# A change to a kernel

A Trainium2 kernel in raw Bass. Each change is traced through the code before it is run; then its result is given, and at the end why.

## The inputs

From the reference program:

~~~python
kernel_name = 'mk_conv_preact_d2_conv_nchw128_r2_985831'
~~~

The reference program's inputs, by name, type and shape:

~~~text
x: float32 [16, 64, 64, 64]
L0_conv_w_in: float32 [128, 64]
L0_conv_b_in: float32 [128]
L0_conv_kg_w1: float32 [128, 128]
L0_conv_kg_b1: float32 [128]
L0_conv_kg_w2: float32 [1152, 128]
L0_conv_kg_b2: float32 [1152]
L0_conv_w_out: float32 [64, 128]
L0_conv_b_out: float32 [64]
L1_conv_w_off: float32 [18, 64, 3, 3]
L1_conv_b_off: float32 [18]
L1_conv_w_mask: float32 [9, 64, 3, 3]
L1_conv_b_mask: float32 [9]
L1_conv_w_def: float32 [64, 64, 3, 3]
L1_conv_w_1x1: float32 [64, 91, 1, 1]
L1_conv_b_1x1: float32 [64]
L1_conv_bn_gamma: float32 [64]
L1_conv_bn_beta: float32 [64]
L1_conv_bn_mean: float32 [64]
L1_conv_bn_var: float32 [64]
~~~

## The kernel

This version passes the check below. Parts that the changes do not touch are left out, as marked.

~~~python
from contextlib import ExitStack
import concourse.bass as bass
from concourse import mybir
F32 = mybir.dt.float32
I32 = mybir.dt.int32
ALU = mybir.AluOpType
ACT = mybir.ActivationFunctionType
B, C, H, W = 16, 64, 64, 64
HID = 2 * C
PIX = H * W
KK = 9
CH = 512
NCH = PIX // CH
ROWS = CH // W
TILES = CH // 128
NT = PIX // 128
PW = W + 2
TR = H + 1
REC = 2 * C
OM = 41
MROW = 32
# ... lines 22 to 39 left out
    for units, step in plan:
# ... lines 41 to 49 left out
MEAN, VAR, POOL, UNITS, KERN = 400, 401, 402, 403, 404
MATH_STEPS = 17
REC_SLOT = 32 * NCH // 2
def build(nc, ins, out):
# ... lines 54 to 57 left out
    with ExitStack() as ctx:
# ... lines 59 to 62 left out
        def sem(name):
            return ctx.enter_context(nc.semaphore(name))
        ident = sb("ident", [128, 128])
        pair2 = sb("pair2", [128, 128])
        grid = sb("grid", [128, NT, 2 * KK])
        base = sb("base", [128, B])
        w_in = sb("w_in", [128, HID])
        w_out = sb("w_out", [HID, 2 * C])
        kg_w1 = sb("kg_w1", [HID, HID])
        kg_w2 = sb("kg_w2", [HID, KK, HID])
# ... lines 73 to 76 left out
        b_1x1 = sb("b_1x1", [C, 1])
        kg_b2 = sb("kg_b2", [HID, KK])
        w_tap = sb("w_tap", [128, KK, C])
        eps_c = sb("eps_c", [128, 1])
        half_c = sb("half_c", [128, 1])
        one_c = sb("one_c", [128, 1])
        half_bom = sb("half_bom", [OM, 1])
        bn_scale = sb("bn_scale", [C, 1])
        bn_shift = sb("bn_shift", [C, 1])
        bn_tmp = sb("bn_tmp", [C, 1])
        stat0 = sb("stat0", [128, NCH, 6])
        aggr0 = sb("aggr0", [128, 2])
        dev0 = sb("dev0", [128, 1])
        sq0 = sb("sq0", [128, 1])
        std0 = sb("std0", [128, 1])
        pooled = sb("pooled", [128, 1])
        hcx = sb("hcx", [128, 1])
# ... lines 94 to 97 left out
        mr0 = sb("mr0", [128, 2])
        kb = sb("kb", [128, KK])
        diag = sb("diag", [128, PE_TAPS, 128])
        yc = sb("yc", [128, 2, CH])
        uc = sb("uc", [128, 2, CH])
# ... lines 103 to 115 left out
        px = sb("px", [128, NT, OM])
        pt = sb("pt", [128, NT, 2 * KK])
        fl = sb("fl", [128, NT, 2 * KK])
        w0 = sb("w0", [128, NT, 2 * KK])
        ti = sb("ti", [128, NT, 2 * KK], I32)
        cat = sb("cat", [128, 2, PIX])
        idx = sb("idx", [128, 2 * NCH, KK, TILES], I32)
        wgt = sb("wgt", [128, 2 * NCH, KK, TILES, 4])
        w_def = wgt[:, :, :, :, :].rearrange("p g k t d -> p (g k t d)")[0:C, 0:KK * HID].rearrange("p (k o) -> p k o", k=KK)
        ixu = sb("ixu", [128, KK, TILES], I32)
# ... lines 126 to 131 stand in the diff
        yo_ps = ps("yo_ps")
        tr_ps = ps("tr_ps")
        om_ps = ps("om_ps")
        ms_ps = ps("ms_ps")
        weights_in = sem("weights_in")
        cleared = sem("cleared")
        border_out = sem("border_out")
        set_chain = sem("set_chain")
        set_dve, set_pe, set_act = sem("set_dve"), sem("set_pe"), sem("set_act")
        tick_pe, tick_act, tick_dve, tick_pool = sem("tick_pe"), sem("tick_act"), sem("tick_dve"), sem("tick_pool")
        x_in = [sem("x_in_lower"), sem("x_in_upper")]
        x_stat_done, kernel_dve, kernel_pe, kernel_act = sem("x_stat_done"), sem("kernel_dve"), sem("kernel_pe"), sem("kernel_act")
        n0_done, xh_mm, xh_done = sem("n0_done"), sem("xh_mm"), sem("xh_done")
        conv, taps_mm = sem("conv"), sem("taps_mm")
        clip, mished = sem("clip"), sem("mished")
        exp_done, ln_done, tanh_done = sem("exp_done"), sem("ln_done"), sem("tanh_done")
        yo_mm, x1_done, st_done = sem("yo_mm"), sem("x1_done"), sem("st_done")
        gn_dve, gn_pe, gn_act = sem("gn_dve"), sem("gn_pe"), sem("gn_act")
        np_done = sem("np_done")
        stg_done, tr_mm, rec_done = sem("stg_done"), sem("tr_mm"), sem("rec_done")
        rec_out = [sem("rec_out0"), sem("rec_out1")]
# ... lines 153 to 159 stand in the diff
        zs_done, th_done, mul_done, oc_done, oc_out = (sem("zs_done"), sem("th_done"), sem("mul_done"),
                                                       sem("oc_done"), sem("oc_out"))
        tick = {"pe": tick_pe, "act": tick_act, "dve": tick_dve, "pool": tick_pool}
        def held(eng, who, s, v):
            eng.wait_ge(s, v)
            eng.sem_inc(tick[who], 1)
        WEIGHTS = {
# ... lines 167 to 171 left out
        }
        ALL_WEIGHTS = 16 * len(WEIGHTS)
        b_in, kg_b1, b_out = vec[:, 0:1], vec[:, 1:2], vec[:, 2:3]
        b_om, gamma, beta = vec[0:OM, 3:4], vec[0:C, 4:5], vec[0:C, 5:6]
# ... lines 176 to 181 stand in the diff
        @block.sync
        def _(sp):
            sp.sem_inc(rec_out[0], 32)
            sp.sem_inc(rec_out[1], 32)
            sp.sem_inc(last_out, 16)
            sp.sem_inc(oc_out, 16)
            def load_x(n, h):
                if not isinstance(n, int) or n > 0:
                    sp.wait_ge(x_in[h], n * 16)
                sp.dma_start(xb[C * h:C * h + C, n % 2, :], x[n, :, :] if isinstance(n, int) else x[bass.ds(n, 1), :, :].rearrange("o c p -> (o c) p")).then_inc(x_in[h], 16)
            def store_last(n):
                sp.wait_ge(last_rec, n + 1)
                sp.dma_start(table[bass.ds((n % 2) * TR + H, 1), 1:1 + W, :].rearrange("o x d -> (o x) d"), rec_l[:, :]).then_inc(last_out, 16)
# ... lines 195 to 249 left out
        def _(pool):
# ... lines 251 to 254 left out
            def image(b):
# ... lines 256 to 258 left out
                with pool.Fori(0, NCH) as g:
                    for k in range(KK):
                        held(pool, "pool", ixu_done, (b * NCH + g) * KK + (k + 1))
                        for t in range(TILES):
                            pool.indirect_dma_start(gat[:, k, t * 2 * REC:(t + 1) * 2 * REC], None, table_rows,
                                                    bass.IndirectOffsetOnAxis(ixu[:, k, t:t + 1], 0)).then_inc(gathered[k], 16)
# ... lines 265 to 267 left out
        def _(pe):
            pe.sem_inc(xh_mm, 2)
            pe.sem_inc(yo_mm, 2)
            pe.sem_inc(tr_mm, 2)
            pe.sem_inc(px_mm, 2)
            pe.sem_inc(z_mm, 3)
            pe.wait_ge(weights_in, ALL_WEIGHTS)
            for k in range(KK):
                m = pe.matmul(tap_ps[k // 8][:, (k % 8) * C:(k % 8 + 1) * C], w_def[:, k, :], w_1x1a[:, :], start=True, stop=True)
            m.then_inc(set_pe, 1)
# ... lines 278 to 297 stand in the diff
                held(pe, "pe", rec_done, n * NCH + 1)
                held(pe, "pe", om_act, n * NCH + 2)
                for j in range(2):
                    q = n * NCH + s * 2 + j
                    pe.wait_ge(n0_done, q + 2)
                    held(pe, "pe", xh_done, q + 1)
                    pe.matmul((xh_ps, yo_ps)[j][:, :], w_in[C:, :], n0[C:, j, :], start=True, stop=True).then_inc(xh_mm, 1)
            def taps(n, s, j):
                held(pe, "pe", xh_done, n * NCH + (NCH + 2))
                held(pe, "pe", kernel_dve, n * KERNEL_STEPS + KERNEL_STEPS)
                held(pe, "pe", conv, (n * NCH + s * 2) * CONV_STEPS + 1)
                for k in range(PE_TAPS):
# ... lines 310 to 321 stand in the diff
            def group_var(n):
                pe.wait_ge(gn_dve, n * GN_STEPS + 4)
                pe.matmul(ms_ps[:, 1:2], pair2[:, :], sq1[:, :], start=True, stop=True).then_inc(gn_pe, 1)
            def last_row(n):
                held(pe, "pe", last_stg, n + 1)
                pe.transpose(ms_ps[0:W, 128:128 + REC], stg_l[:, :], ident[:, :]).then_inc(last_mm, 1)
                held(pe, "pe", last_rec, n + 1)
            def to_table(n, s):
                q0 = n * NCH + s * 2
                for j in range(2):
                    pe.wait_ge(stg_done, q0 + (j + 1))
                    pe.wait_ge(rec_done, q0 + 1)
                    for t in range(TILES):
                        m = pe.transpose((tr_ps, xh_ps)[j][:, t * 128:(t + 1) * 128], stg[:, j, t * 128:(t + 1) * 128], ident[:, :])
                    m.then_inc(tr_mm, 1)
            def offsets(n, c, j):
                held(pe, "pe", om_act, n * NCH + c + 1)
                for i in range(6):
                    m = pe.matmul((om_ps, yo_ps)[j][0:OM, :], w_om[:, i, :], inner(np1, 0, 128, c * ROWS + 2 * (i // 3), i % 3),
                                  start=(i == 0), stop=(i == 5))
                m.then_inc(om_mm, 1)
# ... lines 343 to 369 left out
            x_mean(0)
            x_var(0)
            x_norm(0)
            hidden_units(0)
# ... lines 374 to 391 stand in the diff
                         "last_row": lambda b, g, i: last_row(b + 1), "to_table": lambda b, g, i: to_table(b + 1, i),
                         "offsets": lambda b, g, i: offsets(b + 1, i, i % 2), "to_pixels": lambda b, g, i: to_pixels(b + 1, i)} if more else {}
                if further:
                    steps["hidden"] = lambda b, g, i: hidden(b + 2, i)
# ... lines 396 to 399 left out
                    steps["kernels"] = lambda b, g, i: kernels(b + 2)
                group(b, 0, PLAN_FIRST, sample, steps)
                with pe.Fori(1, 4) as g:
                    group(b, g, PLAN_BLOCK0, sample, steps)
# ... lines 404 to 414 stand in the diff
                image(b, True, True)
            image(B - 2, True, False)
            image(B - 1, False, False)
        @block.scalar
        def _(act):
            act.sem_inc(xh_done, 2)
            act.sem_inc(px_done, 1)
            act.sem_inc(tap_done, 2)
            act.sem_inc(zs_done, 1)
            act.sem_inc(rec_done, 1)
            act.sem_inc(om_act, 2)
            act.wait_ge(weights_in, ALL_WEIGHTS)
            act.wait_ge(cleared, 6)
# ... lines 428 to 458 stand in the diff
            def last_row(n):
                act.wait_ge(np_done, n * 2 + 2)
                act.activation(stg_l[:, :], np1[:, H, 1:1 + W], ACT.Copy).then_inc(last_stg, 1)
                act.wait_ge(last_mm, n + 1)
                act.wait_ge(last_out, n * 16 + 16)
                act.activation(rec_l[:, :], ms_ps[0:W, 128:128 + REC], ACT.Copy).then_inc(last_rec, 1)
            def stage(n, s):
                for j in range(2):
                    held(act, "act", tr_mm, n * NCH + s * 2 + (j + 1))
                    act.activation(stg[:, j, :].rearrange("p (r w) -> p r w", r=ROWS), inner(np1, 0, 128, (s * 2 + j) * ROWS, 1), ACT.Copy).then_inc(stg_done, 1)
            def to_table(n, s):
                for j in range(2):
                    act.wait_ge(tr_mm, n * NCH + s * 2 + (j + 3))
                    act.wait_ge(rec_out[j], (n * (NCH // 2) + s) * 32 + 32)
                    act.activation(rec[:, j, :, :].rearrange("p t d -> p (t d)"), (tr_ps, xh_ps)[j][:, :], ACT.Copy).then_inc(rec_done, 1)
            def offsets(n, c, j):
                q = n * NCH + c
# ... lines 476 to 481 stand in the diff
                act.activation(omc[MROW:OM, j, :], omc[MROW:OM, j, :], ACT.Identity, bias=half_c[MROW:OM, :], scale=0.5).then_inc(om_done, 1)
            def to_pixels(n, s):
                q0 = n * NCH + s * 2
                held(act, "act", om_done, q0 + 2)
                act.activation(cat[0:OM, n % 2, bass.ds(s * (2 * CH), 2 * CH)], omc[:, :, :].rearrange("p j c -> p (j c)"), ACT.Copy).then_inc(cat_done, 2)
                held(act, "act", px_mm, q0 + 4)
                act.activation(px[:, bass.ds(s * (2 * TILES), 2 * TILES), :],
                               ms_ps[:, 0:2 * TILES * OM].rearrange("p (t o) -> p t o", o=OM), ACT.Copy).then_inc(px_done, 2)
            def sample(b, g, lo=0, hi=KK, indices=1):
# ... lines 491 to 494 left out
                for k in range(lo, hi):
# ... lines 496 to 498 left out
                    if indices:
                        act.activation(ixu[:, k, :], idx[:, bass.ds((q + 1) % (2 * NCH), 1), k, :].rearrange("p o t -> p (o t)"), ACT.Copy).then_inc(ixu_done, 1)
# ... lines 501 to 504 left out
                act.activation(zs[:, :], z_ps[0:C, :], ACT.Identity, bias=bn_shift[:, :], scale=bn_scale[:, :]).then_inc(zs_done, 1)
                act.wait_ge(zs_done, q + 2)
                act.activation(th[:, :], zs[:, :], ACT.Tanh, scale=0.5).then_inc(th_done, 1)
# ... lines 508 to 510 left out
                sample(b, g, lo, hi, 0)
            x_var(0)
            x_norm(0)
# ... lines 514 to 535 stand in the diff
                         "stage": lambda b, g, i: stage(b + 1, i), "to_table": lambda b, g, i: to_table(b + 1, i),
                         "offsets": lambda b, g, i: offsets(b + 1, i, i % 2), "to_pixels": lambda b, g, i: to_pixels(b + 1, i)} if more else {}
                if further:
                    steps["hidden"] = lambda b, g, i: hidden(b + 2, i)
                    steps["x_var"] = lambda b, g, i: x_var(b + 2)
                    steps["x_norm"] = lambda b, g, i: x_norm(b + 2)
                    steps["hidden_units"] = lambda b, g, i: hidden_units(b + 2)
                group(b, 0, PLAN_FIRST, sample, steps)
                with act.Fori(1, 4) as g:
                    group(b, g, PLAN_BLOCK0, sample, steps)
# ... lines 546 to 554 stand in the diff
                image(b, True, True)
            image(B - 2, True, False)
            image(B - 1, False, False)
        @block.vector
        def _(dve):
            dve.sem_inc(x1_done, 1)
            dve.sem_inc(oc_done, 1)
            dve.sem_inc(conv, 1)
            dve.sem_inc(n0_done, 1)
# ... lines 564 to 588 stand in the diff
                    held(dve, "dve", xh_mm, q + 1)
                    dve.tensor_scalar(n0[C:, j, :], xb[C:, n % 2, span(s * 2 + j)], mr0[C:, 0:1], mr0[C:, 1:2],
                                      ALU.subtract, ALU.mult).then_inc(n0_done, 1)
            def x_stats(n, s):
                held(dve, "dve", x_in[1], n * 16 + 16)
                for j in range(2):
                    dve.bn_stats(stat0[C:, bass.ds(s * 2 + j, 1), :].rearrange("p o s -> p (o s)"), xb[C:, n % 2, span(s * 2 + j)]).then_inc(x_stat_done, 1)
            def x_mean(n):
                held(dve, "dve", x_stat_done, n * NCH + NCH)
                dve.bn_aggr(aggr0[C:, :], stat0[C:, :, :].rearrange("p c s -> p (c s)")).then_inc(kernel_dve, 1)
# ... lines 599 to 606 stand in the diff
                done = n * KERNEL_STEPS
                dve.wait_ge(kernel_act, n * 3 + 1)
                dve.reciprocal(mr0[C:, 1:2], std0[C:, :]).then_inc(kernel_dve, 1)
                held(dve, "dve", kernel_dve, done + 5)
                dve.tensor_tensor(dev0[C:, :], dev0[C:, :], mr0[C:, 1:2], ALU.mult).then_inc(kernel_dve, 1)
# ... lines 612 to 628 stand in the diff
                            so_far = (tr_ps, om_ps)[j][:, :].rearrange("p (r w) -> p r w", r=ROWS)
                        else:
                            dve.wait_ge(conv, q0 * CONV_STEPS + (2 * (k - PE_TAPS) + j))
                            so_far = acc
                        dve.scalar_tensor_tensor(acc, src, kb[:, k:k + 1], so_far, ALU.mult, ALU.add).then_inc(conv, 1)
# ... lines 634 to 646 stand in the diff
                    q = n * NCH + s * 2 + j
                    own = xb[:, n % 2, span(s * 2 + j)]
                    held(dve, "dve", yo_mm, q + 3)
                    dve.scalar_tensor_tensor(own, (xh_ps, yo_ps)[j][:, :], b_out, own, ALU.add, ALU.add).then_inc(x1_done, 1)
                    held(dve, "dve", x1_done, q + 2)
                    dve.bn_stats(stat1[:, bass.ds(s * 2 + j, 1), :].rearrange("p o s -> p (o s)"), own).then_inc(st_done, 1)
# ... lines 653 to 655 left out
            def group_var(n):
                dve.wait_ge(gn_pe, n * 2 + 1)
                dve.tensor_copy(gmean1[:, :], ms_ps[:, 0:1]).then_inc(gn_dve, 1)
                dve.tensor_tensor(dev1[:, :], aggr1[:, 0:1], ms_ps[:, 0:1], ALU.subtract).then_inc(gn_dve, 1)
                dve.wait_ge(gn_dve, n * GN_STEPS + 3)
                dve.scalar_tensor_tensor(sq1[:, :], dev1[:, :], dev1[:, :], aggr1[:, 1:2], ALU.mult, ALU.add).then_inc(gn_dve, 1)
            def normalise(n, half):
                if half == 0:
                    dve.wait_ge(gn_act, n + 1)
                    dve.reciprocal(rstd1[:, :], std1[:, :]).then_inc(gn_dve, 1)
                    held(dve, "dve", gn_dve, n * GN_STEPS + 5)
                lo, r0 = half * C, 1 - half
# ... lines 668 to 703 stand in the diff
                    held(dve, "dve", math, b * MATH_STEPS + MATH_STEPS)
                for k in range(lo, hi):
                    patch = gat[:, k, :].rearrange("p (n c) -> p n c", c=C)
                    wk = wgt[:, bass.ds(q % (2 * NCH), 1), k, :, :].rearrange("p o t d -> p (o t d)")
                    dve.wait_ge(gathered[k], q * (16 * TILES) + 16 * TILES)
                    dve.tensor_tensor(patch, patch, wk.unsqueeze(2).to_broadcast([128, TILES * 4, C]), ALU.mult).then_inc(scaled, 1)
            def finish(b, g):
                q = b * NCH + g
                dve.wait_ge(th_done, q + 1)
                dve.scalar_tensor_tensor(th[:, :], th[:, :], 1.0, zs[:, :], ALU.add, ALU.mult).then_inc(mul_done, 1)
                dve.wait_ge(mul_done, q + 1)
                held(dve, "dve", oc_out, q * 16 + 16)
                dve.scalar_tensor_tensor(oc[:, :], th[:, :], 0.5, xb[0:C, b % 2, span(g)], ALU.mult, ALU.add).then_inc(oc_done, 1)
# ... lines 717 to 732 stand in the diff
            for half in range(2):
# ... lines 734 to 741 stand in the diff
                         "residual": lambda b, g, i: residual(b + 1, g), "group_mean": lambda b, g, i: group_mean(b + 1),
                         "group_var": lambda b, g, i: group_var(b + 1), "normalise": lambda b, g, i: normalise(b + 1, i),
                         "points": lambda b, g, i: points(b + 1, i)} if more else {}
# ... lines 745 to 753 left out
                with dve.Fori(1, 4) as g:
                    group(b, g, PLAN_BLOCK0, sample, steps)
                group(b, 4, PLAN_NORM, sample, steps)
# ... lines 757 to 767 stand in the diff
            image(B - 2, True, False)
            image(B - 1, False, False)
def kernel(**inputs):
# ... lines 771 to 781 left out
    grid = np.zeros((128, NT, 2 * KK), np.float32)
# ... lines 783 to 786 left out
    arrays["w_in"] = np.ascontiguousarray(np.tile(get("L0_conv_w_in").T, (2, 1)))
    arrays["w_out"] = np.tile(get("L0_conv_w_out").T, (1, 2))
# ... lines 789 to 824 left out
~~~

## The check

Each version is built for the chip and then run in the instruction-level simulator with its race detector on. The run must end, and the outputs must be finite and agree with the reference within bounds. A version can fail by a data race, a semaphore race, a deadlock, NaN or inf, wrong values, a read of memory that it has not written, or a refusal by the build. The simulator fills memory that was never written with NaN and refuses most reads of bytes that still belong to an earlier tile.

## Change 1, to the kernel above

~~~diff
--- before.py
+++ after.py
@@ -126,6 +126,7 @@
         gat = sb("gat", [128, KK, TILES * 2 * REC])
         val = sb("val", [128, 3, CH])
         oc = sb("oc", [C, CH])
+        work = [(yc, uc), tuple(gat[:, i, :].rearrange("p (j c) -> p j c", j=2) for i in range(2))]
         tap_ps = [ps("tap_ps0"), ps("tap_ps1")]
         z_ps = ps("z_ps")
         xh_ps = ps("xh_ps")
@@ -153,7 +154,7 @@
         last_stg, last_mm, last_rec, last_out = sem("last_stg"), sem("last_mm"), sem("last_rec"), sem("last_out")
         om_mm, om_act, om_done, cat_done = sem("om_mm"), sem("om_act"), sem("om_done"), sem("cat_done")
         px_mm, px_done = sem("px_mm"), sem("px_done")
-        math = sem("math")
+        math, first_math = sem("math"), sem("first_math")
         ixu_done = sem("ixu_done")
         gathered = [sem(f"gathered{k}") for k in range(KK)]
         scaled, tap_mm, tap_done, z_mm = sem("scaled"), sem("tap_mm"), sem("tap_done"), sem("z_mm")
@@ -176,6 +177,8 @@
         bn_mean, bn_var = vec[0:C, 6:7], vec[0:C, 7:8]
         def span(c):
             return bass.ds(c * CH, CH)
+        def steps_ps(n):
+            return z_ps if isinstance(n, int) and n == 1 else ms_ps
         def inner(buf, lo, hi, r0, c0):
             return buf[lo:hi, bass.ds(r0, ROWS), c0:c0 + W]
         block = ctx.enter_context(nc.Block())
@@ -278,20 +281,20 @@
             pe.wait_ge(set_dve, 1)
             def x_mean(n):
                 pe.wait_ge(kernel_dve, n * KERNEL_STEPS + 1)
-                pe.matmul(ms_ps[:, MEAN:MEAN + 1], pair2[C:, :], aggr0[C:, 0:1], start=True, stop=True).then_inc(kernel_pe, 1)
+                pe.matmul(steps_ps(n)[:, MEAN:MEAN + 1], pair2[C:, :], aggr0[C:, 0:1], start=True, stop=True).then_inc(kernel_pe, 1)
             def x_var(n):
                 pe.wait_ge(kernel_dve, n * KERNEL_STEPS + 4)
-                pe.matmul(ms_ps[:, VAR:VAR + 1], pair2[C:, :], sq0[C:, :], start=True, stop=True).then_inc(kernel_pe, 1)
+                pe.matmul(steps_ps(n)[:, VAR:VAR + 1], pair2[C:, :], sq0[C:, :], start=True, stop=True).then_inc(kernel_pe, 1)
             def x_norm(n):
                 pe.wait_ge(kernel_dve, n * KERNEL_STEPS + 6)
-                pe.matmul(ms_ps[:, POOL:POOL + 1], w_in[C:, :], dev0[C:, :], start=True, stop=True).then_inc(kernel_pe, 1)
+                pe.matmul(steps_ps(n)[:, POOL:POOL + 1], w_in[C:, :], dev0[C:, :], start=True, stop=True).then_inc(kernel_pe, 1)
             def hidden_units(n):
                 pe.wait_ge(kernel_act, n * 3 + 2)
-                pe.matmul(ms_ps[:, UNITS:UNITS + 1], kg_w1[:, :], pooled[:, :], start=True, stop=True).then_inc(kernel_pe, 1)
+                pe.matmul(steps_ps(n)[:, UNITS:UNITS + 1], kg_w1[:, :], pooled[:, :], start=True, stop=True).then_inc(kernel_pe, 1)
             def kernels(n):
                 pe.wait_ge(kernel_act, n * 3 + 3)
                 for k in range(KK):
-                    m = pe.matmul(ms_ps[:, KERN + k:KERN + k + 1], kg_w2[:, k, :], hcx[:, :], start=True, stop=True)
+                    m = pe.matmul(steps_ps(n)[:, KERN + k:KERN + k + 1], kg_w2[:, k, :], hcx[:, :], start=True, stop=True)
                 m.then_inc(kernel_pe, 1)
             def hidden(n, s):
                 held(pe, "pe", x1_done, n * NCH + 1)
@@ -310,12 +313,12 @@
                     m = pe.matmul((tr_ps, om_ps)[j][:, :], diag[:, k, :], inner(xh, 0, 128, (s * 2 + j) * ROWS + k // 3, k % 3),
                                   start=(k == 0), stop=(k == PE_TAPS - 1))
                 m.then_inc(taps_mm, 1)
-            def project(n, s):
+            def project(n, s, buf=0):
                 for j in range(2):
                     q = n * NCH + s * 2 + j
                     pe.wait_ge(mished, q + 1)
                     pe.wait_ge(x1_done, n * NCH + s * 2 + 1)
-                    pe.matmul((xh_ps, yo_ps)[j][:, :], w_out[:, :], uc[:, j, :], start=True, stop=True).then_inc(yo_mm, 1)
+                    pe.matmul((xh_ps, yo_ps)[j][:, :], w_out[:, :], work[buf][1][:, j, :], start=True, stop=True).then_inc(yo_mm, 1)
             def group_mean(n):
                 pe.wait_ge(gn_dve, n * GN_STEPS + 1)
                 pe.matmul(ms_ps[:, 0:1], pair2[:, :], aggr1[:, 0:1], start=True, stop=True).then_inc(gn_pe, 1)
@@ -374,18 +377,32 @@
             kernels(0)
             for s in range(NCH // 2):
                 hidden(0, s)
-            with pe.Fori(0, NCH // 2) as s:
-                for j in range(2):
-                    taps(0, s, j)
-                project(0, s)
+            for s in range(NCH // 2 + 1):
+                for j in range(2):
+                    if s < NCH // 2:
+                        taps(0, s, j)
+                if s > 0:
+                    project(0, s - 1, (s - 1) % 2)
             group_mean(0)
             group_var(0)
             last_row(0)
-            with pe.Fori(0, NCH // 2) as s:
-                to_table(0, s)
-                offsets(0, s * 2, 0)
-                offsets(0, s * 2 + 1, 1)
+            to_table(0, 0)
+            for s in range(NCH // 2):
+                for j in range(2):
+                    offsets(0, s * 2 + j, j)
+                if s == 0:
+                    to_table(0, 1)
                 to_pixels(0, s)
+                if s == 0:
+                    to_table(0, 2)
+                    to_table(0, 3)
+                    x_mean(1)
+                if s == 1:
+                    x_var(1)
+                if s == 2:
+                    x_norm(1)
+                    hidden_units(1)
+                    kernels(1)
             def image(b, more, further):
                 steps = {"taps": lambda b, g, i: taps(b + 1, g, i), "project": lambda b, g, i: project(b + 1, g),
                          "group_mean": lambda b, g, i: group_mean(b + 1), "group_var": lambda b, g, i: group_var(b + 1),
@@ -404,11 +421,6 @@
                 group(b, 4, PLAN_NORM, sample, steps)
                 for i in range(3):
                     group(b, 5 + i, PLAN_PREPARE[i], sample, steps)
-            x_mean(1)
-            x_var(1)
-            x_norm(1)
-            hidden_units(1)
-            kernels(1)
             for s in range(NCH // 2):
                 hidden(1, s)
             with pe.Fori(0, B - 2) as b:
@@ -428,31 +440,34 @@
             act.activation(bn_tmp[:, :], bn_var, ACT.Sqrt, bias=eps_c[0:C, :]).then_inc(set_act, 1)
             def x_var(n):
                 act.wait_ge(kernel_pe, n * 5 + 2)
-                act.activation(std0[:, :], ms_ps[:, VAR:VAR + 1], ACT.Sqrt, bias=eps_c[:, :]).then_inc(kernel_act, 1)
+                act.activation(std0[:, :], steps_ps(n)[:, VAR:VAR + 1], ACT.Sqrt, bias=eps_c[:, :]).then_inc(kernel_act, 1)
             def x_norm(n):
                 act.wait_ge(kernel_pe, n * 5 + 3)
-                act.activation(pooled[:, :], ms_ps[:, POOL:POOL + 1], ACT.Identity, bias=b_in).then_inc(kernel_act, 1)
+                act.activation(pooled[:, :], steps_ps(n)[:, POOL:POOL + 1], ACT.Identity, bias=b_in).then_inc(kernel_act, 1)
             def hidden_units(n):
                 act.wait_ge(kernel_pe, n * 5 + 4)
-                act.activation(hcx[:, :], ms_ps[:, UNITS:UNITS + 1], ACT.Relu, bias=kg_b1).then_inc(kernel_act, 1)
+                act.activation(hcx[:, :], steps_ps(n)[:, UNITS:UNITS + 1], ACT.Relu, bias=kg_b1).then_inc(kernel_act, 1)
             def hidden(n, s):
                 held(act, "act", conv, n * (NCH * CONV_STEPS) + 1)
                 for j in range(2):
                     held(act, "act", xh_mm, n * NCH + s * 2 + (j + 3))
                     act.activation(inner(xh, 0, 128, (s * 2 + j) * ROWS + 1, 1), (xh_ps, yo_ps)[j][:, :].rearrange("p (r w) -> p r w", r=ROWS),
                                    ACT.Identity, bias=b_in).then_inc(xh_done, 1)
-            def exp(n, s):
+            def exp(n, s, buf=0):
+                u = work[buf][1]
                 for j in range(2):
                     act.wait_ge(clip, n * NCH + s * 2 + (j + 1))
-                    act.activation(uc[:, j, :], uc[:, j, :], ACT.Exp).then_inc(exp_done, 1)
-            def ln(n, s):
+                    act.activation(u[:, j, :], u[:, j, :], ACT.Exp).then_inc(exp_done, 1)
+            def ln(n, s, buf=0):
+                u = work[buf][1]
                 for j in range(2):
                     act.wait_ge(exp_done, n * NCH + s * 2 + (j + 1))
-                    act.activation(uc[:, j, :], uc[:, j, :], ACT.Ln, bias=one_c[:, :]).then_inc(ln_done, 1)
-            def tanh(n, s):
+                    act.activation(u[:, j, :], u[:, j, :], ACT.Ln, bias=one_c[:, :]).then_inc(ln_done, 1)
+            def tanh(n, s, buf=0):
+                u = work[buf][1]
                 for j in range(2):
                     act.wait_ge(ln_done, n * NCH + s * 2 + (j + 1))
-                    act.activation(uc[:, j, :], uc[:, j, :], ACT.Tanh).then_inc(tanh_done, 1)
+                    act.activation(u[:, j, :], u[:, j, :], ACT.Tanh).then_inc(tanh_done, 1)
             def group_var(n):
                 act.wait_ge(gn_pe, n * 2 + 2)
                 act.activation(std1[:, :], ms_ps[:, 1:2], ACT.Sqrt, bias=eps_c[:, :]).then_inc(gn_act, 1)
@@ -476,6 +491,8 @@
                 bank = (om_ps, yo_ps)[j]
                 act.wait_ge(om_mm, q + 1)
                 act.wait_ge(px_mm, q + 1)
+                if not isinstance(n, int) or c > 1:
+                    act.wait_ge(cat_done, q - j)
                 act.activation(omc[0:MROW, j, :], bank[0:MROW, :], ACT.Identity, bias=b_om[0:MROW, :])
                 act.activation(omc[MROW:OM, j, :], bank[MROW:OM, :], ACT.Tanh, bias=half_bom[MROW:OM, :], scale=0.5).then_inc(om_act, 1)
                 act.wait_ge(om_act, q + 3)
@@ -514,22 +531,35 @@
             hidden_units(0)
             for s in range(NCH // 2):
                 hidden(0, s)
-            with act.Fori(0, NCH // 2) as s:
-                exp(0, s)
-                ln(0, s)
-                tanh(0, s)
+            for s in range(NCH // 2):
+                exp(0, s, s % 2)
+                ln(0, s, s % 2)
+                tanh(0, s, s % 2)
             act.wait_ge(set_dve, 2)
             group_var(0)
             last_row(0)
-            with act.Fori(0, NCH // 2) as s:
-                stage(0, s)
-                to_table(0, s)
-                offsets(0, s * 2, 0)
-                offsets(0, s * 2 + 1, 1)
+            stage(0, 0)
+            to_table(0, 0)
+            for s in range(NCH // 2):
+                if s == 0:
+                    stage(0, 1)
+                for j in range(2):
+                    offsets(0, s * 2 + j, j)
+                if s == 0:
+                    to_table(0, 1)
                 to_pixels(0, s)
-            act.wait_ge(math, MATH_STEPS)
-            for k in range(KK):
-                act.activation(ixu[:, k, :], idx[:, 0, k, :], ACT.Copy).then_inc(ixu_done, 1)
+                if s == 0:
+                    for i in (2, 3):
+                        stage(0, i)
+                        to_table(0, i)
+                    act.wait_ge(first_math, MATH_STEPS)
+                    for k in range(KK):
+                        act.activation(ixu[:, k, :], idx[:, 0, k, :], ACT.Copy).then_inc(ixu_done, 1)
+                if s == 1:
+                    x_var(1)
+                if s == 2:
+                    x_norm(1)
+                    hidden_units(1)
             def image(b, more, further):
                 steps = {"exp": lambda b, g, i: exp(b + 1, g), "ln": lambda b, g, i: ln(b + 1, g), "tanh": lambda b, g, i: tanh(b + 1, g),
                          "group_var": lambda b, g, i: group_var(b + 1), "last_row": lambda b, g, i: last_row(b + 1),
@@ -546,9 +576,6 @@
                 group(b, 4, PLAN_NORM, sample, steps)
                 for i in range(3):
                     group(b, 5 + i, PLAN_PREPARE[i], (sample, sample, sample_last if more else sample_end)[i], steps)
-            x_var(1)
-            x_norm(1)
-            hidden_units(1)
             for s in range(NCH // 2):
                 hidden(1, s)
             with act.Fori(0, B - 2) as b:
@@ -564,25 +591,6 @@
             dve.memset(eps_c[:, :], EPS).then_inc(cleared, 1)
             dve.memset(half_c[:, :], 0.5).then_inc(cleared, 1)
             dve.memset(one_c[:, :], 1.0).then_inc(cleared, 1)
-            step = [0]
-            chain = set_chain
-            def then(inst):
-                step[0] += 1
-                inst.then_inc(chain, 1)
-                dve.wait_ge(chain, step[0])
-            dve.wait_ge(weights_in, ALL_WEIGHTS)
-            dve.wait_ge(set_pe, 1)
-            then(dve.tensor_copy(w_tap[:, 0:8, :].rearrange("p k c -> p (k c)"), tap_ps[0][:, :]))
-            then(dve.tensor_copy(w_tap[:, 8, :], tap_ps[1][:, 0:C]))
-            dve.sem_inc(set_dve, 1)
-            dve.wait_ge(set_act, 1)
-            then(dve.reciprocal(bn_scale[:, :], bn_tmp[:, :]))
-            then(dve.tensor_tensor(bn_scale[:, :], bn_scale[:, :], gamma, ALU.mult))
-            then(dve.tensor_tensor(bn_shift[:, :], b_1x1[:, :], bn_mean, ALU.subtract))
-            then(dve.tensor_tensor(bn_shift[:, :], bn_shift[:, :], bn_scale[:, :], ALU.mult))
-            then(dve.tensor_tensor(bn_shift[:, :], bn_shift[:, :], beta, ALU.add))
-            then(dve.tensor_scalar(half_bom[:, :], b_om, 0.5, None, ALU.mult))
-            dve.sem_inc(set_dve, 1)
             def hidden(n, s):
                 for j in range(2):
                     q = n * NCH + s * 2 + j
@@ -599,8 +607,8 @@
             def x_var(n):
                 done = n * KERNEL_STEPS
                 dve.wait_ge(kernel_pe, n * 5 + 1)
-                dve.tensor_copy(mr0[C:, 0:1], ms_ps[C:, MEAN:MEAN + 1]).then_inc(kernel_dve, 1)
-                dve.tensor_tensor(dev0[C:, :], aggr0[C:, 0:1], ms_ps[C:, MEAN:MEAN + 1], ALU.subtract).then_inc(kernel_dve, 1)
+                dve.tensor_copy(mr0[C:, 0:1], steps_ps(n)[C:, MEAN:MEAN + 1]).then_inc(kernel_dve, 1)
+                dve.tensor_tensor(dev0[C:, :], aggr0[C:, 0:1], steps_ps(n)[C:, MEAN:MEAN + 1], ALU.subtract).then_inc(kernel_dve, 1)
                 dve.wait_ge(kernel_dve, done + 3)
                 dve.scalar_tensor_tensor(sq0[C:, :], dev0[C:, :], dev0[C:, :], aggr0[C:, 1:2], ALU.mult, ALU.add).then_inc(kernel_dve, 1)
             def x_norm(n):
@@ -612,17 +620,17 @@
             def kernels(n):
                 done = n * KERNEL_STEPS
                 dve.wait_ge(kernel_pe, n * 5 + 5)
-                dve.tensor_tensor(kb[:, :], ms_ps[:, KERN:KERN + KK], kg_b2[:, :], ALU.add).then_inc(kernel_dve, 1)
+                dve.tensor_tensor(kb[:, :], steps_ps(n)[:, KERN:KERN + KK], kg_b2[:, :], ALU.add).then_inc(kernel_dve, 1)
                 held(dve, "dve", kernel_dve, done + 7)
                 for k in range(PE_TAPS):
                     dve.tensor_scalar(diag[:, k, :], ident[:, :], kb[:, k:k + 1], None, ALU.mult).then_inc(kernel_dve, 1)
-            def convolve(n, s, row):
+            def convolve(n, s, row, buf=0):
                 if row == 1:
                     held(dve, "dve", xh_done, n * NCH + (NCH + 2))
                 q0 = n * NCH + s * 2
                 for k in range(3 * row, 3 * row + 3):
                     for j in range(2):
-                        acc = yc[:, j, :].rearrange("p (r w) -> p r w", r=ROWS)
+                        acc = work[buf][0][:, j, :].rearrange("p (r w) -> p r w", r=ROWS)
                         src = inner(xh, 0, 128, (s * 2 + j) * ROWS + k // 3, k % 3)
                         if k == PE_TAPS:
                             dve.wait_ge(taps_mm, q0 + (j + 1))
@@ -634,13 +642,16 @@
                 if row < 2:
                     return
                 for j in range(2):
-                    dve.wait_ge(yo_mm, q0 + (j + 1))
+                    if not isinstance(n, int) or n > 0:
+                        dve.wait_ge(yo_mm, q0 + (j + 1))
+                    elif s > 1:
+                        dve.wait_ge(yo_mm, q0 + (j - 1))
                     dve.wait_ge(conv, q0 * CONV_STEPS + (2 * CONV_STEPS + j))
-                    dve.tensor_scalar(uc[:, j, :], yc[:, j, :], 20.0, None, ALU.min).then_inc(clip, 1)
-            def project(n, s):
+                    dve.tensor_scalar(work[buf][1][:, j, :], work[buf][0][:, j, :], 20.0, None, ALU.min).then_inc(clip, 1)
+            def project(n, s, buf=0):
                 for j in range(2):
                     dve.wait_ge(tanh_done, n * NCH + s * 2 + (j + 1))
-                    dve.tensor_tensor(uc[:, j, :], uc[:, j, :], yc[:, j, :], ALU.mult).then_inc(mished, 1)
+                    dve.tensor_tensor(work[buf][1][:, j, :], work[buf][1][:, j, :], work[buf][0][:, j, :], ALU.mult).then_inc(mished, 1)
             def residual(n, s):
                 held(dve, "dve", x_in[0], n * 16 + 16)
                 for j in range(2):
@@ -668,36 +679,42 @@
                 dve.tensor_scalar(np1[lo:lo + C, r0:r0 + H, 1:1 + W],
                                   xb[lo:lo + C, n % 2, :].rearrange("p (r w) -> p r w", r=H),
                                   gmean1[lo:lo + C, :], rstd1[lo:lo + C, :], ALU.subtract, ALU.mult).then_inc(np_done, 1)
-            def points(n, part):
+            def points_of(n, part, counter, before, g0, groups):
                 def then(i, inst):
-                    inst.then_inc(math, 1)
-                    held(dve, "dve", math, n * MATH_STEPS + i)
-                slots = bass.ds((n % 2) * NCH, NCH)
+                    inst.then_inc(counter, 1)
+                    held(dve, "dve", counter, before + i)
+                slots = bass.ds((n % 2) * NCH + g0, groups)
+                tiles = bass.ds(g0 * TILES, groups * TILES)
                 if part == 0:
-                    held(dve, "dve", px_done, n * NCH + (NCH + 1))
-                    then(1, dve.tensor_tensor(pt[:, :, :], px[:, :, 0:2 * KK], grid[:, :, :], ALU.add))
-                    then(2, dve.tensor_scalar(pt[:, :, :], pt[:, :, :], -1.0, float(H), ALU.max, ALU.min))
-                    then(3, dve.tensor_copy(ti[:, :, :], pt[:, :, :]))
-                    then(4, dve.tensor_copy(fl[:, :, :], ti[:, :, :]))
-                    then(5, dve.tensor_tensor(w0[:, :, :], fl[:, :, :], pt[:, :, :], ALU.is_gt))
-                    then(6, dve.tensor_tensor(fl[:, :, :], fl[:, :, :], w0[:, :, :], ALU.subtract))
+                    held(dve, "dve", px_done, n * NCH + (g0 + groups + 1))
+                    then(1, dve.tensor_tensor(pt[:, tiles, :], px[:, tiles, 0:2 * KK], grid[:, tiles, :], ALU.add))
+                    then(2, dve.tensor_scalar(pt[:, tiles, :], pt[:, tiles, :], -1.0, float(H), ALU.max, ALU.min))
+                    then(3, dve.tensor_copy(ti[:, tiles, :], pt[:, tiles, :]))
+                    then(4, dve.tensor_copy(fl[:, tiles, :], ti[:, tiles, :]))
+                    then(5, dve.tensor_tensor(w0[:, tiles, :], fl[:, tiles, :], pt[:, tiles, :], ALU.is_gt))
+                    then(6, dve.tensor_tensor(fl[:, tiles, :], fl[:, tiles, :], w0[:, tiles, :], ALU.subtract))
                 if part == 1:
-                    then(7, dve.tensor_scalar(fl[:, :, :], fl[:, :, :], float(H - 1), None, ALU.min))
-                    then(8, dve.tensor_tensor(pt[:, :, :], pt[:, :, :], fl[:, :, :], ALU.subtract))
-                    then(9, dve.tensor_scalar(w0[:, :, :], pt[:, :, :], -1.0, 1.0, ALU.mult, ALU.add))
-                    then(10, dve.scalar_tensor_tensor(fl[:, :, 0:KK], fl[:, :, 0:KK], float(PW), fl[:, :, KK:2 * KK], ALU.mult, ALU.add))
+                    then(7, dve.tensor_scalar(fl[:, tiles, :], fl[:, tiles, :], float(H - 1), None, ALU.min))
+                    then(8, dve.tensor_tensor(pt[:, tiles, :], pt[:, tiles, :], fl[:, tiles, :], ALU.subtract))
+                    then(9, dve.tensor_scalar(w0[:, tiles, :], pt[:, tiles, :], -1.0, 1.0, ALU.mult, ALU.add))
+                    then(10, dve.scalar_tensor_tensor(fl[:, tiles, 0:KK], fl[:, tiles, 0:KK], float(PW), fl[:, tiles, KK:2 * KK], ALU.mult, ALU.add))
                     then(11, dve.tensor_scalar(idx[:, slots, :, :].rearrange("p g k t -> p g t k"),
-                                               fl[:, :, 0:KK].rearrange("p (g t) k -> p g t k", g=NCH),
+                                               fl[:, tiles, 0:KK].rearrange("p (g t) k -> p g t k", g=groups),
                                                base[:, bass.ds(n, 1)], None, ALU.add))
                 if part == 2:
-                    then(12, dve.tensor_tensor(w0[:, :, 0:KK], w0[:, :, 0:KK], px[:, :, MROW:OM], ALU.mult))
-                    then(13, dve.tensor_tensor(pt[:, :, 0:KK], pt[:, :, 0:KK], px[:, :, MROW:OM], ALU.mult))
+                    then(12, dve.tensor_tensor(w0[:, tiles, 0:KK], w0[:, tiles, 0:KK], px[:, tiles, MROW:OM], ALU.mult))
+                    then(13, dve.tensor_tensor(pt[:, tiles, 0:KK], pt[:, tiles, 0:KK], px[:, tiles, MROW:OM], ALU.mult))
                     wx, wy = (w0, pt), (w0, pt)
                     for d in range(4):
                         then(14 + d, dve.tensor_tensor(
                             wgt[:, slots, :, :, d].rearrange("p g k t -> p g t k"),
-                            wx[d // 2][:, :, KK:2 * KK].rearrange("p (g t) k -> p g t k", g=NCH),
-                            wy[d % 2][:, :, 0:KK].rearrange("p (g t) k -> p g t k", g=NCH), ALU.mult))
+                            wx[d // 2][:, tiles, KK:2 * KK].rearrange("p (g t) k -> p g t k", g=groups),
+                            wy[d % 2][:, tiles, 0:KK].rearrange("p (g t) k -> p g t k", g=groups), ALU.mult))
+            def points(n, part):
+                points_of(n, part, math, n * MATH_STEPS, 0, NCH)
+            def first_points(s):
+                for part in range(3):
+                    points_of(0, part, first_math, s * MATH_STEPS, 2 * s, 2)
             def sample(b, g, lo=0, hi=KK):
                 q = b * NCH + g
                 if lo == 0:
@@ -717,16 +734,37 @@
             for s in range(NCH // 2):
                 x_stats(0, s)
             x_mean(0)
+            step = [0]
+            chain = set_chain
+            def then(inst):
+                step[0] += 1
+                inst.then_inc(chain, 1)
+                dve.wait_ge(chain, step[0])
+            dve.wait_ge(weights_in, ALL_WEIGHTS)
+            dve.wait_ge(set_pe, 1)
+            then(dve.tensor_copy(w_tap[:, 0:8, :].rearrange("p k c -> p (k c)"), tap_ps[0][:, :]))
+            then(dve.tensor_copy(w_tap[:, 8, :], tap_ps[1][:, 0:C]))
+            dve.sem_inc(set_dve, 1)
+            dve.wait_ge(set_act, 1)
+            then(dve.reciprocal(bn_scale[:, :], bn_tmp[:, :]))
+            then(dve.tensor_tensor(bn_scale[:, :], bn_scale[:, :], gamma, ALU.mult))
+            then(dve.tensor_tensor(bn_shift[:, :], b_1x1[:, :], bn_mean, ALU.subtract))
+            then(dve.tensor_tensor(bn_shift[:, :], bn_shift[:, :], bn_scale[:, :], ALU.mult))
+            then(dve.tensor_tensor(bn_shift[:, :], bn_shift[:, :], beta, ALU.add))
+            then(dve.tensor_scalar(half_bom[:, :], b_om, 0.5, None, ALU.mult))
+            dve.sem_inc(set_dve, 1)
             x_var(0)
             x_norm(0)
             kernels(0)
             for s in range(NCH // 2):
                 hidden(0, s)
-            with dve.Fori(0, NCH // 2) as s:
-                for row in (1, 2):
-                    convolve(0, s, row)
-                project(0, s)
-                residual(0, s)
+            for s in range(NCH // 2 + 1):
+                if s < NCH // 2:
+                    for row in (1, 2):
+                        convolve(0, s, row, s % 2)
+                if s > 0:
+                    project(0, s - 1, (s - 1) % 2)
+                    residual(0, s - 1)
             dve.wait_ge(border_out, 48)
             group_mean(0)
             group_var(0)
@@ -734,8 +772,16 @@
                 normalise(0, half)
             for s in range(NCH // 2):
                 x_stats(1, s)
-            for part in range(3):
-                points(0, part)
+            x_mean(1)
+            first_points(0)
+            x_var(1)
+            first_points(1)
+            x_norm(1)
+            first_points(2)
+            kernels(1)
+            hidden(1, 0)
+            first_points(3)
+            dve.sem_inc(math, MATH_STEPS)
             def image(b, more, further):
                 steps = {"convolve": lambda b, g, i: convolve(b + 1, g, i),
                          "project": lambda b, g, i: project(b + 1, g),
@@ -757,11 +803,7 @@
                 for i in range(3):
                     group(b, 5 + i, PLAN_PREPARE[i], sample, steps)
                 finish(b, NCH - 1)
-            x_mean(1)
-            x_var(1)
-            x_norm(1)
-            kernels(1)
-            for s in range(NCH // 2):
+            for s in range(1, NCH // 2):
                 hidden(1, s)
             with dve.Fori(0, B - 2) as b:
                 image(b, True, True)
~~~

### Trace

1. Diff inventory, in order.
 - `work` is new: buffer 0 is (yc, uc), buffer 1 is views of `gat[:,0]` and `gat[:,1]`.
 - `first_math` is added.
 - `steps_ps(n)` sends the kernel steps of literal image 1 to `z_ps`.
 - PE: x_mean..kernels use `steps_ps`. `project` takes a buffer. The prologue is unrolled with project one trip late. The table/offset prologue is reordered, with image 1's kernel steps inside it and the later copy of them removed.
 - ACT: the same bank choice, `exp/ln/tanh` take a buffer, `offsets` waits on `cat_done`, and the prologue is reordered the same way.
 - DVE: the set-up chain moves after `x_mean(0)`. `convolve`/`project` take a buffer, and the clip wait differs for n=0. `points` is generalised to tile ranges. The prologue has four `first_points`, the steps of image 1 and `hidden(1, 0)`, then `sem_inc(math, 17)`.

2. Shapes. `gat[:, i, :]` has TILES*2*REC = 4*2*128 = 1024 floats, so j=2 gives c=512=CH, the shape of yc and uc. No SBUF is added. The views are fp32 SBUF operands, legal for PE, ACT and DVE.

3. Moved set-up. Does anything read set-up data too early? `x_stats(0)` waits `x_in[1]`, and `x_mean` uses only stat0. PE issues the tap matmuls, then waits `set_dve` 1. DVE reaches `wait_ge(set_pe, 1)` without needing PE, and ACT's `set_act` needs only weights and `cleared`. The DVE memsets still come first. x_var(0), which needs PE's x_mean, comes after `sem_inc(set_dve, 1)`, so there is no cycle. half_bom is read by ACT after `wait_ge(set_dve, 2)`.

4. Skewed convolution, deadlock question. PE order: taps(0), taps(1), project(0), taps(2), project(1), taps(3), project(2), project(3). DVE order: conv(0), conv(1), project(0), residual(0), conv(2), and so on.
 - taps(s) needs all of conv(s-1), which DVE issues before project(s-1).
 - conv(s) needs taps_mm, which PE issues before project(s-1).
 - project(s-1) on PE needs `x1_done` 2(s-1)+1. With the initial 1 that is residual(s-2), already issued.
 - ACT goes exp, ln, tanh per s, fed by the clip.
 The last trip, s=4, only projects and adds buffer 1 (s=3). Every wait has an earlier producer.

5. Reuse of the work buffers. Clip of s=2, j=0 waits `yo_mm` 3, that is 2 initial plus matmul 0. j=1 waits 4. s=3 waits 5 and 6, giving matmuls 2 and 3. The general value 2s+j-1 equals 2 + (2(s-2)+j+1). For s=0 and 1 no matmul has read the buffers. yc of s=2 is rewritten after residual(0) held `yo_mm` 3 and 4, and those matmuls waited on `mished`, so the DVE reads of yc and the ACT steps are complete. For runtime n, and for integer 15, the old wait stays.

6. PSUM in the same stretch. Could PE write xh_ps or yo_ps while DVE reads them? project(s) waits until both residual reads of s-1 are complete. tr_ps and om_ps are rewritten only after `conv` 12s+1. The banks differ in all other overlaps.

7. gat lent to the prologue against the gathers. Pool issues each gather after `held(pool, "pool", ixu_done, ...)`. ACT makes ixu after `first_math` 17, produced by DVE after residual(3), which held `yo_mm` 10. The last PE read of gat1 and the DVE read of gat0 are thus complete and chained to the first gather.

8. Table/offset order on PE and ACT.
 - ACT stages 0 and copies its records. stage 1 needs `tr_mm` 3 and 4, present after PE's to_table 0.
 - offsets 0 and 1 need `om_mm` 1 and 2, and `px_mm` 1 and 2 (the initial 2). PE needs `om_act` 1 and 2 (the initial 2).
 - PE to_table 1 needs stg_done 3 and 4, and rec_done 3; both exist. ACT then waits tr_mm 5 and 6.
 - to_pixels 0: om_done 2, cat_done becomes 2, px_mm 4, px_done 3. PE's body is left out.
 - PE to_table 2 and 3 need rec_done 5 and 7. ACT stages and copies each in the same order.
 The rec_out waits ask for 64, 96 and 128, that is, the previous store; SP's loop is not printed, but the record order is unchanged.

9. The new `cat_done` wait. c=2 and 3 ask 2, c=4 and 5 ask 4, c=6 and 7 ask 6, each already posted by the to_pixels before. It orders the omc rewrite after the cat copy. For runtime n at c=0 it asks n*8, all copies of the prior images. Inside an image the plan is left out, but `px_mm` q+1 already demanded pixel work of the previous pair.

10. Cross-engine order of image 1's steps.
 - PE x_mean(1) needs kernel_dve 11, from DVE x_mean(1), before first_points(0), without PE help.
 - first_points(0) needs px_done 3, present. ACT's wait on 17 is met.
 - DVE x_var(1) needs kernel_pe 6, from x_mean(1). first_points(1) needs px_done 5, which trip s=1 supplies before either engine reaches x_var(1).
 - PE x_var(1) needs kernel_dve 14, and ACT then posts kernel_act 4 for DVE x_norm(1).
 - first_points(2) needs px_done 7, from trip 2, before PE's x_norm(1), whose kernel_dve 16 is already issued.
 - DVE kernels(1) needs kernel_pe 10, at the end of trip 2. first_points(3) needs px_done 9, from trip 3, which waits on none of the later DVE work.
 No cycle.

11. z_ps. PE x_var waits both DVE reads of MEAN. x_norm waits kernel_dve 16, which lies behind ACT's VAR read. hidden_units and kernels wait kernel_act 5 and 6. Does image 0's first z matmul collide with DVE's KERN read? PE hidden(1, s) waits n0_done, posted after kernels(1) held kernel_dve 17; the read is finished. A start flag clears bits across the bank, not data, so each single-matmul column survives. Steps inside images use runtime b+2 and ms_ps on all three engines alike.

12. Overwrites by image 1's steps: diag was read by taps(0), whose taps_mm DVE waited on. kb and mr0 readers are earlier DVE instructions, complete by the waits on conv and on PE's use of n0. hidden(1, 0) waits xh_mm 9 and 10, so n0's old readers are done.

13. Points by quarters. Tiles 8s..8s+7 match ACT's px slice, and groups 2s and 2s+1 match slots. Counter targets 17s+i agree with the completions. Four calls cover 32 tiles and 8 groups. `fl` split with g=2 gives t=4. wgt overwrites w_def only after set_pe.

14. Readers after first_math. ACT reads idx 0 after 17. idx 2 onward is read in image 0, after ACT hidden(1,3), whose input DVE makes after first_points(3). `math` jumps to 17 after the held 68, so sample(0) and points(1) count on correctly. Pool's waits on the table are left out; its gathers still need stored records.

15. Weighing. The riskiest access is gat as scratch shortly before gathers fill it; `act.wait_ge(first_math, MATH_STEPS)` before the ixu copies closes it. The interleaved prologue has no cycle and no bank overlap in the printed lines. Remaining risk is in the unprinted SP, Pool and to_pixels bodies. The forecast is a pass.

Verdict before the run: it passes the check (chance of passing: 85 in 100).

### Result

The version passed the check.

## Why change 1 passed

A near version failed with a data race:

~~~text
PsumBankConflict: PSUM bank conflict (core 0): PE WRITE(ms_ps) and the earlier DVE READ(ms_ps) both use PSUM bank 7, partitions 64-95, and nothing orders them: the earlier instruction is DVE instruction #152 and engine PE is only synchronized with DVE instructions through #150.
Prior Instruction I-6666 : DVE TensorTensor out=[dt.float32@dev0_set+64:[[1, 64], [1, 1]]] in=[dt.float32@aggr0_set+128:[[2, 64], [1, 1]], dt.float32@ms_ps_set+33168:[[512, 64], [1, 1]]] op=AluOpType.subtract  update:S[kernel_dve]++1
[cut]
~~~

From that version to this one (the hunks that bear on the fault; one other is left out):

~~~diff
--- before.py
+++ after.py
@@ -178,4 +178,6 @@
         def span(c):
             return bass.ds(c * CH, CH)
+        def steps_ps(n):
+            return z_ps if isinstance(n, int) and n == 1 else ms_ps
         def inner(buf, lo, hi, r0, c0):
             return buf[lo:hi, bass.ds(r0, ROWS), c0:c0 + W]
@@ -280,18 +282,18 @@
             def x_mean(n):
                 pe.wait_ge(kernel_dve, n * KERNEL_STEPS + 1)
-                pe.matmul(ms_ps[:, MEAN:MEAN + 1], pair2[C:, :], aggr0[C:, 0:1], start=True, stop=True).then_inc(kernel_pe, 1)
+                pe.matmul(steps_ps(n)[:, MEAN:MEAN + 1], pair2[C:, :], aggr0[C:, 0:1], start=True, stop=True).then_inc(kernel_pe, 1)
             def x_var(n):
                 pe.wait_ge(kernel_dve, n * KERNEL_STEPS + 4)
-                pe.matmul(ms_ps[:, VAR:VAR + 1], pair2[C:, :], sq0[C:, :], start=True, stop=True).then_inc(kernel_pe, 1)
+                pe.matmul(steps_ps(n)[:, VAR:VAR + 1], pair2[C:, :], sq0[C:, :], start=True, stop=True).then_inc(kernel_pe, 1)
             def x_norm(n):
                 pe.wait_ge(kernel_dve, n * KERNEL_STEPS + 6)
-                pe.matmul(ms_ps[:, POOL:POOL + 1], w_in[C:, :], dev0[C:, :], start=True, stop=True).then_inc(kernel_pe, 1)
+                pe.matmul(steps_ps(n)[:, POOL:POOL + 1], w_in[C:, :], dev0[C:, :], start=True, stop=True).then_inc(kernel_pe, 1)
             def hidden_units(n):
                 pe.wait_ge(kernel_act, n * 3 + 2)
-                pe.matmul(ms_ps[:, UNITS:UNITS + 1], kg_w1[:, :], pooled[:, :], start=True, stop=True).then_inc(kernel_pe, 1)
+                pe.matmul(steps_ps(n)[:, UNITS:UNITS + 1], kg_w1[:, :], pooled[:, :], start=True, stop=True).then_inc(kernel_pe, 1)
             def kernels(n):
                 pe.wait_ge(kernel_act, n * 3 + 3)
                 for k in range(KK):
-                    m = pe.matmul(ms_ps[:, KERN + k:KERN + k + 1], kg_w2[:, k, :], hcx[:, :], start=True, stop=True)
+                    m = pe.matmul(steps_ps(n)[:, KERN + k:KERN + k + 1], kg_w2[:, k, :], hcx[:, :], start=True, stop=True)
                 m.then_inc(kernel_pe, 1)
             def hidden(n, s):
@@ -439,11 +441,11 @@
             def x_var(n):
                 act.wait_ge(kernel_pe, n * 5 + 2)
-                act.activation(std0[:, :], ms_ps[:, VAR:VAR + 1], ACT.Sqrt, bias=eps_c[:, :]).then_inc(kernel_act, 1)
+                act.activation(std0[:, :], steps_ps(n)[:, VAR:VAR + 1], ACT.Sqrt, bias=eps_c[:, :]).then_inc(kernel_act, 1)
             def x_norm(n):
                 act.wait_ge(kernel_pe, n * 5 + 3)
-                act.activation(pooled[:, :], ms_ps[:, POOL:POOL + 1], ACT.Identity, bias=b_in).then_inc(kernel_act, 1)
+                act.activation(pooled[:, :], steps_ps(n)[:, POOL:POOL + 1], ACT.Identity, bias=b_in).then_inc(kernel_act, 1)
             def hidden_units(n):
                 act.wait_ge(kernel_pe, n * 5 + 4)
-                act.activation(hcx[:, :], ms_ps[:, UNITS:UNITS + 1], ACT.Relu, bias=kg_b1).then_inc(kernel_act, 1)
+                act.activation(hcx[:, :], steps_ps(n)[:, UNITS:UNITS + 1], ACT.Relu, bias=kg_b1).then_inc(kernel_act, 1)
             def hidden(n, s):
                 held(act, "act", conv, n * (NCH * CONV_STEPS) + 1)
@@ -604,6 +608,6 @@
                 done = n * KERNEL_STEPS
                 dve.wait_ge(kernel_pe, n * 5 + 1)
-                dve.tensor_copy(mr0[C:, 0:1], ms_ps[C:, MEAN:MEAN + 1]).then_inc(kernel_dve, 1)
-                dve.tensor_tensor(dev0[C:, :], aggr0[C:, 0:1], ms_ps[C:, MEAN:MEAN + 1], ALU.subtract).then_inc(kernel_dve, 1)
+                dve.tensor_copy(mr0[C:, 0:1], steps_ps(n)[C:, MEAN:MEAN + 1]).then_inc(kernel_dve, 1)
+                dve.tensor_tensor(dev0[C:, :], aggr0[C:, 0:1], steps_ps(n)[C:, MEAN:MEAN + 1], ALU.subtract).then_inc(kernel_dve, 1)
                 dve.wait_ge(kernel_dve, done + 3)
                 dve.scalar_tensor_tensor(sq0[C:, :], dev0[C:, :], dev0[C:, :], aggr0[C:, 1:2], ALU.mult, ALU.add).then_inc(kernel_dve, 1)
@@ -617,5 +621,5 @@
                 done = n * KERNEL_STEPS
                 dve.wait_ge(kernel_pe, n * 5 + 5)
-                dve.tensor_tensor(kb[:, :], ms_ps[:, KERN:KERN + KK], kg_b2[:, :], ALU.add).then_inc(kernel_dve, 1)
+                dve.tensor_tensor(kb[:, :], steps_ps(n)[:, KERN:KERN + KK], kg_b2[:, :], ALU.add).then_inc(kernel_dve, 1)
                 held(dve, "dve", kernel_dve, done + 7)
                 for k in range(PE_TAPS):
~~~

The place that could break is the PSUM bank that image 1's kernel steps use while image 0's pixel steps still run. PE issues `x_mean(1)` in trip 0, then offsets and `to_pixels(0, 1)`, and only then `x_var(1)`, whose `pe.wait_ge(kernel_dve, n * KERNEL_STEPS + 4)` (14) covers DVE's two MEAN reads. PE's `to_pixels` body is left out, but ACT's copy of `ms_ps[:, 0:2 * TILES * OM]` after `px_mm` shows that it fills ms_ps.

The near version kept MEAN in ms_ps. Its message names a PE write of ms_ps against the DVE subtract into dev0 from `aggr0` and `ms_ps`, the second MEAN read in `x_var`, with PE synchronised through #150 and the read at #152. The PE write is not named; likely it is the pixel work of trip 1. Different columns do not help: the rule, from the message and the Trainium skill's PSUM page, goes by bank and quadrant.

`return z_ps if isinstance(n, int) and n == 1 else ms_ps` moves all five steps of image 1 to a bank that the prologue otherwise leaves idle. Inside z_ps, waits 14 and 16 on `kernel_dve` and 5 and 6 on `kernel_act` order each write after the reads before it. PE's `hidden(1, 0)` waits `n0_done` 10, which DVE posts after its KERN read. The near version also lacked the `cat_done` wait; its message does not concern that line.

On a chip. No chip run of this version is shown, and a pass in the simulator leaves that open.

The trace in hindsight. The forecast was right. Steps 10 and 11 decided it: no cycle in the interleaved prologue, and each z_ps access ordered. The trace never asked why image 1 had to leave ms_ps: the window between `x_mean(1)` and `x_var(1)`, in which PE does pixel work, is missing, and step 15 gave the riskiest place to `gat`. Steps 8 and 10 rested on PE's left-out `to_pixels`, and steps 8 and 14 on left-out SP and Pool lines; the pass settles those doubts for the simulator only.

To carry over. When steps of a next image are interleaved with work that fills the same PSUM bank, check every write by the first engine between its own step and its next wait on the reader, by bank and quadrant rather than by column.
